# Two selective-scan image layers, then two Fourier mixing layers with FP8 FFN

A Trainium2 kernel in Tile, and a series of changes to it. Each change is traced through the code, then its result is given.

`build` runs two `vss_layer` calls and then `token_layers`, and each of the three loops over the images with `tc.For_i(0, nb, 1)`. A `vss_layer` normalises the image and projects it on TensorE, applies a depthwise convolution as nine diagonal matmuls, scans the state in chunks of 1024 with `tensor_tensor_scan`, and then normalises and projects back, with `scr` in DRAM and the SBUF tiles `u` and `y` holding what passes between its parts. `token_layers` keeps DFT tables and weights in SBUF, and for each image runs `attn` (64×64-point DFT factors as matmuls, a diagonal complex product, and the inverse) and `ffn` (FP8 matmuls) on the resident tile `t`. Every on-chip tile comes from a Tile pool whose tags have a fixed number of slots, so the SBUF pools open together must fit in an SBUF partition. Tile derives the semaphores from the tile accesses and makes a slot's next write wait for the readers of its previous tile.

## The inputs

The reference program's inputs, by name, type and shape:

~~~text
x: float32 [8, 64, 64, 96]
L0_conv_in_proj_w: float32 [384, 96]
L0_conv_conv_w: float32 [192, 1, 3, 3]
L0_conv_conv_b: float32 [192]
L0_conv_x_proj_w: float32 [4, 38, 192]
L0_conv_dt_projs_w: float32 [4, 192, 6]
L0_conv_dt_projs_b: float32 [4, 192]
L0_conv_A_logs: float32 [4, 192, 16]
L0_conv_Ds: float32 [4, 192]
L0_conv_ln_g: float32 [192]
L0_conv_ln_b: float32 [192]
L0_conv_out_proj_w: float32 [96, 192]
L1_conv_in_proj_w: float32 [384, 96]
L1_conv_conv_w: float32 [192, 1, 3, 3]
L1_conv_conv_b: float32 [192]
L1_conv_x_proj_weight: float32 [4, 38, 192]
L1_conv_dt_projs_weight: float32 [4, 192, 6]
L1_conv_dt_projs_bias: float32 [4, 192]
L1_conv_A_logs: float32 [768, 16]
L1_conv_Ds: float32 [768]
L1_conv_out_norm_g: float32 [192]
L1_conv_out_norm_b: float32 [192]
L1_conv_out_proj_w: float32 [96, 192]
L2_attn_w1: float32 [192, 96]
L2_attn_bn1_gamma: float32 [192]
L2_attn_bn1_beta: float32 [192]
L2_attn_bn1_mean: float32 [192]
L2_attn_bn1_var: float32 [192]
L2_attn_r: float32 [192, 192]
L2_attn_i: float32 [192, 192]
L2_attn_rb: float32 [192]
L2_attn_ib: float32 [192]
L2_attn_w2: float32 [96, 192]
L2_attn_bn2_gamma: float32 [96]
L2_attn_bn2_beta: float32 [96]
L2_attn_bn2_mean: float32 [96]
L2_attn_bn2_var: float32 [96]
L2_ffn_W1: float32 [384, 96]
L2_ffn_b1: float32 [384]
L2_ffn_W2: float32 [96, 384]
L2_ffn_b2: float32 [96]
L3_attn_w1: float32 [192, 96]
L3_attn_bn1_gamma: float32 [192]
L3_attn_bn1_beta: float32 [192]
L3_attn_bn1_mean: float32 [192]
L3_attn_bn1_var: float32 [192]
L3_attn_r: float32 [192, 192]
L3_attn_i: float32 [192, 192]
L3_attn_rb: float32 [192]
L3_attn_ib: float32 [192]
L3_attn_w2: float32 [96, 192]
L3_attn_bn2_gamma: float32 [96]
L3_attn_bn2_beta: float32 [96]
L3_attn_bn2_mean: float32 [96]
L3_attn_bn2_var: float32 [96]
L3_ffn_W1: float32 [384, 96]
L3_ffn_b1: float32 [384]
L3_ffn_W2: float32 [96, 384]
L3_ffn_b2: float32 [96]
~~~

## The kernel

This version passes the check below.

~~~python
from contextlib import ExitStack
import numpy as np
import concourse.bass as bass
import concourse.tile as tile
from concourse import mybir
from concourse.bass import ds, ts
from concourse.masks import make_identity
F32 = mybir.dt.float32
F16 = mybir.dt.float16
F8 = mybir.dt.float8e5
AF = mybir.ActivationFunctionType
ALU = mybir.AluOpType
PSUM = bass.MemoryType.PSUM
DRAM = bass.MemoryType.DRAM
NB = 8
HW = 64
L = HW * HW
C = 96
DI = 192
DT_ = DI - 128
NS = 16
R = 6
XR = R + 2 * NS
TB = 512
NTB = L // TB
CH = 1024
NCH = L // CH
HID = 4 * C
NHC = HID // 128
EPS = 1e-5
def rep(ap, n):
    return ap.unsqueeze(0).to_broadcast([n] + list(ap.shape))
def rsqrt(nc, wk, out, var):
    n, m = out.shape
    v = wk.tile([n, m], F32, name="rq_v")
    q = wk.tile([n, m], F32, name="rq_q", bufs=1)
    nc.vector.tensor_scalar_add(v, var, EPS)
    nc.scalar.activation(q, v, AF.Sqrt)
    nc.vector.reciprocal(out, q)
    nc.scalar.activation(q, out, AF.Square)
    nc.vector.scalar_tensor_tensor(v, v, -0.5, q, op0=ALU.mult, op1=ALU.mult)
    nc.vector.scalar_tensor_tensor(out, v, 1.5, out, op0=ALU.add, op1=ALU.mult)
def vss_layer(tc, cn, w, src, dst, scr, first, nb):
    nc = tc.nc
    with ExitStack() as ctx:
        cp = ctx.enter_context(tc.tile_pool(name="vss_c", bufs=1))
        dtw = cp.tile([2 * R, 6, 128], F32, name="dtw")
        dtb = cp.tile([128, 6], F32, name="dtb")
        amat = cp.tile([128, 6, NS], F32, name="amat")
        dsk = cp.tile([128, 6], F32, name="dsk")
        dsum = cp.tile([128, 3], F32, name="dsum")
        lng = cp.tile([128, 2], F32, name="lng")
        lnb = cp.tile([128, 2], F32, name="lnb")
        om = cp.tile([128, C], F32, name="om")
        ot = cp.tile([DT_, C], F32, name="ot")
        nc.vector.memset(dtw, 0.0)
        for j in range(2):
            for s in range(3):
                q = 3 * j + s
                parts = [(s, 0, 0, 128)] if s < 2 else [(0, 128, 0, DT_), (1, 128, DT_, DT_)]
                for d, c0, p0, n in parts:
                    k = 2 * j + d
                    r0 = R * (p0 // DT_)
                    nc.sync.dma_start(dtw[r0 : r0 + R, q, p0 : p0 + n], w["dtT"][k, :, c0 : c0 + n])
                    nc.sync.dma_start(dtb[p0 : p0 + n, q : q + 1], w["dtb"][k, c0 : c0 + n, :])
                    nc.sync.dma_start(amat[p0 : p0 + n, q, :], w["alog"][k, c0 : c0 + n, :])
                    nc.sync.dma_start(dsk[p0 : p0 + n, q : q + 1], w["ds"][k, c0 : c0 + n, :])
        nc.scalar.activation(amat, amat, AF.Exp)
        nc.vector.tensor_scalar_mul(amat, amat, -1.0)
        nc.vector.tensor_add(dsum, dsk[:, 0:3], dsk[:, 3:6])
        for t, name in ((lng, "lng"), (lnb, "lnb")):
            nc.sync.dma_start(t[:, 0:1], w[name][0:128, :])
            nc.sync.dma_start(t[0:DT_, 1:2], w[name][128:DI, :])
        nc.sync.dma_start(om, w["outT"][0:128, :])
        nc.sync.dma_start(ot, w["outT"][128:DI, :])
        with tc.For_i(0, nb, 1) as b:
            with tc.tile_pool(name="uy", bufs=1) as uy:
                u = [uy.tile([128, L], F32, name=f"u{s}") for s in range(3)]
                vss_front(tc, cn, w, src, scr, first, b, u)
                y = [uy.tile([128, L], F32, name=f"y{s}") for s in range(3)]
                vss_scan(tc, cn, scr, u, y, dtw, dtb, amat, dsum)
                res = scr["xT"] if first else src[ds(b, 1)].rearrange("o c l -> c (o l)")
                out = dst[ds(b, 1)].rearrange("o c l -> c (o l)")
                vss_back(tc, cn, scr, y, lng, lnb, om, ot, res, out)
def vss_front(tc, cn, w, src, scr, first, b, u):
    nc = tc.nc
    ident = cn["ident"]
    with ExitStack() as ctx:
        cp = ctx.enter_context(tc.tile_pool(name="fr_c", bufs=1))
        big = ctx.enter_context(tc.tile_pool(name="fr_big", bufs=1))
        wk = ctx.enter_context(tc.tile_pool(name="fr_wk", bufs=3))
        ps = ctx.enter_context(tc.tile_pool(name="fr_ps", bufs=2, space=PSUM))
        xT = big.tile([C, L], F32, name="xT")
        if first:
            xtok = big.tile([128, L // 128, C], F32, name="xtok")
            nc.sync.dma_start(
                xtok, src[ds(b, 1)].rearrange("o (i p) c -> p (o i) c", p=128)
            )
            for i in range(NTB):
                pt = ps.tile([C, TB], F32, name="pt", tag="pa")
                for t in range(4):
                    nc.tensor.transpose(pt[:, ts(t, 128)], xtok[:, 4 * i + t, :], ident)
                nc.scalar.copy(xT[:, ts(i, TB)], pt)
            nc.sync.dma_start(scr["xT"], xT)
        else:
            nc.sync.dma_start(xT, src[ds(b, 1)].rearrange("o c l -> c (o l)"))
        win = cp.tile([C, 448], F32, name="win")
        nc.sync.dma_start(win[:, 0:DI], w["inT"][:, 0:DI])
        nc.sync.dma_start(win[:, DI:256], w["inT"][:, 128:DI])
        nc.sync.dma_start(win[:, 256:448], w["inT"][:, DI : 2 * DI])
        cw = cp.tile([128, 2, 9], F32, name="cw")
        cb = cp.tile([128, 2], F32, name="cb")
        xpm = cp.tile([128, 2, 2 * XR], F32, name="xpm")
        xpt = cp.tile([128, 2 * XR], F32, name="xpt")
        nc.sync.dma_start(cw[:, 0, :], w["cw"][0:128, :])
        nc.sync.dma_start(cb[:, 0:1], w["cb"][0:128, :])
        nc.sync.dma_start(xpm, w["xpT"][0:128])
        for d in range(2):
            rows = slice(d * DT_, (d + 1) * DT_)
            nc.sync.dma_start(cw[rows, 1, :], w["cw"][128:DI, :])
            nc.sync.dma_start(cb[rows, 1:2], w["cb"][128:DI, :])
            nc.sync.dma_start(xpt[rows, :], w["xpT"][128:DI, d, :])
        diag = cp.tile([128, 2, 9, 128], F32, name="diag")
        for h in range(2):
            for t in range(9):
                nc.vector.tensor_scalar_mul(diag[:, h, t, :], ident, cw[:, h, t : t + 1])
        st = wk.tile([C, NTB, 6], F32, name="st")
        for i in range(NTB):
            nc.vector.bn_stats(st[:, i, :], xT[:, ts(i, TB)])
        mv = wk.tile([C, 2], F32, name="mv")
        nc.vector.bn_aggr(mv, st.rearrange("p a b -> p (a b)"))
        pm = ps.tile([C, 1], F32, name="pm", tag="pa")
        nc.tensor.matmul(pm, cn["grp"], mv[:, 0:1], start=True, stop=True)
        mg = wk.tile([C, 1], F32, name="mg")
        nc.vector.tensor_copy(mg, pm)
        dm = wk.tile([C, 1], F32, name="dm")
        nc.vector.tensor_sub(dm, mv[:, 0:1], mg)
        nc.vector.tensor_mul(dm, dm, dm)
        nc.vector.tensor_add(dm, dm, mv[:, 1:2])
        pv = ps.tile([C, 1], F32, name="pv", tag="pa")
        nc.tensor.matmul(pv, cn["grp"], dm, start=True, stop=True)
        rs = wk.tile([C, 1], F32, name="rs")
        rsqrt(nc, wk, rs, pv)
        xn = big.tile([C, L], F32, name="xn")
        nc.vector.tensor_scalar(xn, xT, mg, rs, op0=ALU.subtract, op1=ALU.mult)
        pad = [big.tile([128, HW + 2, HW + 2], F32, name=f"pad{h}") for h in range(2)]
        for h in range(2):
            nc.vector.memset(pad[h][:, 0, :], 0.0)
            nc.vector.memset(pad[h][:, HW + 1, :], 0.0)
            nc.vector.memset(pad[h][:, 1 : HW + 1, 0:1], 0.0)
            nc.vector.memset(pad[h][:, 1 : HW + 1, HW + 1 : HW + 2], 0.0)
        for i in range(NTB):
            cols = ts(i, TB)
            for h in range(2):
                pp = ps.tile([128, TB], F32, name="pp", tag="pa")
                nc.tensor.matmul(pp, win[:, ts(h, 128)], xn[:, cols], start=True, stop=True)
                nc.vector.tensor_copy(
                    pad[h][:, 8 * i + 1 : 8 * i + 9, 1 : HW + 1],
                    pp.rearrange("p (a b) -> p a b", b=HW),
                )
            for h, n in ((0, 128), (1, DT_)):
                pz = ps.tile([128, TB], F32, name="pz", tag="pb")
                nc.tensor.matmul(
                    pz[:n], win[:, 256 + 128 * h : 256 + 128 * h + n], xn[:, cols], start=True, stop=True
                )
                zs = wk.tile([128, TB], F32, name="zs")
                nc.scalar.activation(zs[:n], pz[:n], AF.Silu)
                nc.sync.dma_start(scr["z"][128 * h : 128 * h + n, cols], zs[:n])
        by_col = [t.rearrange("p (w h) -> p h w", w=HW) for t in u]
        for i in range(NTB):
            rows = slice(8 * i, 8 * i + 8)
            for h in range(2):
                pc = ps.tile([128, 8, HW], F32, name="pc", tag="pc")
                for t in range(9):
                    dy, dx = divmod(t, 3)
                    nc.tensor.matmul(
                        pc,
                        diag[:, h, t, :],
                        pad[h][:, 8 * i + dy : 8 * i + dy + 8, dx : dx + HW],
                        start=t == 0,
                        stop=t == 8,
                    )
                if h == 0:
                    ub = u[0][:, ts(i, TB)].rearrange("p (a b) -> p a b", b=HW)
                    nc.scalar.activation(ub, pc, AF.Silu, bias=cb[:, 0:1])
                    nc.vector.tensor_copy(by_col[1][:, rows, :], ub)
                else:
                    ub = u[2][:DT_, ts(i, TB)].rearrange("p (a b) -> p a b", b=HW)
                    nc.scalar.activation(ub, pc[:DT_], AF.Silu, bias=cb[:DT_, 1:2])
                    nc.scalar.activation(by_col[2][DT_:, rows, :], pc[DT_:], AF.Silu, bias=cb[DT_:, 1:2])
        for d in range(2):
            rows = slice(d * DT_, (d + 1) * DT_)
            for i in range(NTB):
                px = ps.tile([2 * XR, TB], F32, name="px", tag="pb")
                nc.tensor.matmul(px, xpm[:, d, :], u[d][:, ts(i, TB)], start=True, stop=False)
                nc.tensor.matmul(px, xpt[rows, :], u[2][rows, ts(i, TB)], start=False, stop=True)
                xd = wk.tile([2 * XR, TB], F32, name="xd")
                nc.vector.tensor_copy(xd, px)
                nc.sync.dma_start(scr["xd"][d, :, ts(i, TB)], xd)
def vss_scan(tc, cn, scr, u, y, dtw, dtb, amat, dsum):
    nc = tc.nc
    ident, xd = cn["ident"], scr["xd"]
    with ExitStack() as ctx:
        one = ctx.enter_context(tc.tile_pool(name="sc_1", bufs=1))
        two = ctx.enter_context(tc.tile_pool(name="sc_2", bufs=2))
        three = ctx.enter_context(tc.tile_pool(name="sc_3", bufs=3))
        ps = ctx.enter_context(tc.tile_pool(name="sc_ps", bufs=2, space=PSUM))
        for j in range(2):
            step = slice(None, None, 1 if j == 0 else -1)
            last = CH - 1 if j == 0 else 0
            order = list(range(NCH))[step]
            for s in range(3):
                q = 3 * j + s
                carry = two.tile([128, NS], F32, name="carry")
                halves = [(s, slice(0, 128))] if s < 2 else [(0, slice(0, DT_)), (1, slice(DT_, 128))]
                kr = R * len(halves)
                for c in order:
                    cols = ts(c, CH)
                    dts = two.tile([2 * R, CH], F32, name="dts")
                    for n, (d, _) in enumerate(halves):
                        nc.sync.dma_start(dts[n * R : (n + 1) * R, :], xd[d, j * XR : j * XR + R, cols])
                    pd = ps.tile([128, CH], F32, name="pd")
                    for t in range(CH // TB):
                        nc.tensor.matmul(
                            pd[:, ts(t, TB)], dtw[:kr, q, :], dts[:kr, ts(t, TB)], start=True, stop=True
                        )
                    ez = one.tile([128, CH], F32, name="ez")
                    nc.scalar.activation(ez, pd, AF.Abs, bias=dtb[:, q : q + 1])
                    rl = one.tile([128, CH], F32, name="rl")
                    nc.scalar.activation(rl, pd, AF.Relu, bias=dtb[:, q : q + 1])
                    nc.scalar.activation(ez, ez, AF.Exp, scale=-1.0)
                    dt = two.tile([128, CH], F32, name="dt")
                    nc.scalar.activation(dt, ez, AF.Ln, bias=1.0)
                    ls = one.tile([128, CH], F32, name="ls")
                    nc.vector.tensor_scalar(ls, ez, 1.0, -1.0, op0=ALU.add, op1=ALU.add)
                    nc.gpsimd.tensor_sub(ls, ez, ls)
                    nc.gpsimd.tensor_add(rl, rl, ls)
                    nc.vector.tensor_add(dt, dt, rl)
                    dtu = two.tile([128, CH], F32, name="dtu")
                    nc.vector.tensor_mul(dtu, dt, u[s][:, cols])
                    py = ps.tile([128, CH], F32, name="py")
                    for n in range(0, NS, 2):
                        bb = two.tile([128, 2, CH], F32, name="bb")
                        cc = three.tile([128, 2, CH], F32, name="cc")
                        for t, r0 in ((bb, j * XR + R + n), (cc, j * XR + R + NS + n)):
                            for d, rows in halves:
                                nc.sync.dma_start(
                                    t[rows], rep(xd[d, r0 : r0 + 2, cols], rows.stop - rows.start)
                                )
                        hh = two.tile([128, 2, CH], F32, name="hh")
                        nc.gpsimd.tensor_mul(hh, bb, dtu.unsqueeze(1).to_broadcast([128, 2, CH]))
                        for i in range(2):
                            da = three.tile([128, CH], F32, name="da")
                            nc.scalar.activation(da, dt, AF.Exp, scale=amat[:, q, n + i : n + i + 1])
                            nc.vector.tensor_tensor_scan(
                                hh[:, i, step],
                                da[:, step],
                                hh[:, i, step],
                                0.0 if c == order[0] else carry[:, n + i : n + i + 1],
                                op0=ALU.mult,
                                op1=ALU.add,
                            )
                        if c != order[-1]:
                            nc.scalar.copy(carry[:, n : n + 2], hh[:, :, last])
                        nc.vector.tensor_mul(cc, cc, hh)
                        for i in range(2):
                            for t in range(CH // TB):
                                nc.tensor.matmul(
                                    py[:, ts(t, TB)],
                                    ident,
                                    cc[:, i, ts(t, TB)],
                                    start=n + i == 0,
                                    stop=n + i == NS - 1,
                                )
                    if j == 0:
                        nc.vector.scalar_tensor_tensor(
                            y[s][:, cols], u[s][:, cols], dsum[:, s : s + 1], py, op0=ALU.mult, op1=ALU.add
                        )
                    else:
                        nc.vector.tensor_add(y[s][:, cols], y[s][:, cols], py)
def vss_back(tc, cn, scr, y, lng, lnb, om, ot, res, out):
    nc = tc.nc
    mean = cn["mean_di"]
    with ExitStack() as ctx:
        big = ctx.enter_context(tc.tile_pool(name="bk_big", bufs=1))
        wk = ctx.enter_context(tc.tile_pool(name="bk_wk", bufs=2))
        ps = ctx.enter_context(tc.tile_pool(name="bk_ps", bufs=2, space=PSUM))
        yt = big.tile([DT_, L], F32, name="yt")
        nc.sync.dma_start(yt, y[2][DT_:, :])
        halves = [
            (y[0], y[1].rearrange("p (w h) -> p h w", w=HW), 128),
            (y[2], yt.rearrange("p (w h) -> p h w", w=HW), DT_),
        ]
        for i in range(NTB):
            cols = ts(i, TB)
            xr = wk.tile([C, TB], F32, name="xr")
            nc.sync.dma_start(xr, res[:, cols])
            yb, zb = [], []
            for h, (yr, yc, n) in enumerate(halves):
                zt = wk.tile([128, TB], F32, name=f"zt{h}")
                nc.sync.dma_start(zt[:n], scr["z"][128 * h : 128 * h + n, cols])
                t = wk.tile([128, TB], F32, name=f"yb{h}")
                (nc.vector if h == 0 else nc.gpsimd).tensor_add(
                    t[:n].rearrange("p (a b) -> p a b", b=HW),
                    yr[:n, cols].rearrange("p (a b) -> p a b", b=HW),
                    yc[:, 8 * i : 8 * i + 8, :],
                )
                yb.append(t[:n])
                zb.append(zt[:n])
            pm = ps.tile([128, TB], F32, name="pm")
            nc.tensor.matmul(pm, mean, yb[0], start=True, stop=False)
            nc.tensor.matmul(pm, mean[:DT_], yb[1], start=False, stop=True)
            pv = ps.tile([128, TB], F32, name="pv")
            for h, (_, _, n) in enumerate(halves):
                nc.vector.tensor_sub(yb[h], yb[h], pm[:n])
                sq = wk.tile([128, TB], F32, name="sq")
                nc.scalar.activation(sq[:n], yb[h], AF.Square)
                nc.tensor.matmul(pv, mean[:n], sq[:n], start=h == 0, stop=h == 1)
            rs = wk.tile([128, TB], F32, name="rs")
            rsqrt(nc, wk, rs, pv)
            po = ps.tile([C, TB], F32, name="po")
            for h, (_, _, n) in enumerate(halves):
                nc.vector.tensor_mul(yb[h], yb[h], rs[:n])
                nc.scalar.activation(
                    yb[h], yb[h], AF.Identity, bias=lnb[:n, h : h + 1], scale=lng[:n, h : h + 1]
                )
                nc.gpsimd.tensor_mul(yb[h], yb[h], zb[h])
                nc.tensor.matmul(po, om if h == 0 else ot, yb[h], start=h == 0, stop=h == 1)
            nc.vector.tensor_add(xr, xr, po)
            nc.sync.dma_start(out[:, cols], xr)
def dft_tables():
    a = np.arange(64)
    t1 = 2 * np.pi * np.outer(a, a) / 64
    w1 = np.concatenate([np.cos(t1), -np.sin(t1)], 1)
    th = 2 * np.pi * ((a[:, None, None] * (a[None, :, None] + 64 * a[None, None, :])) % 4096) / 4096
    cos, sin = np.cos(th) / 64, np.sin(th) / 64
    fwd = np.concatenate(
        [np.concatenate([sin, cos, -sin], 2), np.concatenate([-cos, sin, cos], 2)], 0
    )
    gi = np.concatenate(
        [np.concatenate([np.cos(t1), np.sin(t1)], 1), np.concatenate([-np.sin(t1), np.cos(t1)], 1)], 0
    )
    ph = 2 * np.pi * ((a[:, None, None] * (a[None, :, None] + 64 * a[None, None, :])) % 4096) / 4096
    inv = np.concatenate([np.cos(ph) / 64, -np.sin(ph) / 64], 0)
    return {
        "tab_w1": w1.astype(np.float32),
        "tab_fwd": fwd.astype(np.float32),
        "tab_gi": gi.astype(np.float32),
        "tab_inv": inv.astype(np.float32),
    }
def layer_norm(nc, cn, wk, ps, t, out):
    pm = ps.tile([C, TB], F32, name="ln_pm", tag="ln")
    nc.tensor.matmul(pm, cn["mean_c"], t, start=True, stop=True)
    d = wk.tile([C, TB], F32, name="ln_d")
    nc.vector.tensor_sub(d, t, pm)
    sq = wk.tile([C, TB], F32, name="ln_sq")
    nc.scalar.activation(sq, d, AF.Square)
    pv = ps.tile([C, TB], F32, name="ln_pv", tag="ln")
    nc.tensor.matmul(pv, cn["mean_c"], sq, start=True, stop=True)
    rsqrt(nc, wk, sq, pv)
    nc.vector.tensor_tensor(out, d, sq, op=ALU.mult, saturate=False)
def load_token_layer(tc, cp, w, i):
    nc = tc.nc
    k = {}
    with tc.tile_pool(name=f"la{i}", bufs=1) as tp:
        w1 = cp.tile([C + 1, DI], F32, name=f"w1_{i}")
        bn = tp.tile([C + 1, 4, DI], F32, name="bn")
        for n, name in enumerate(("g1", "b1", "m1", "v1")):
            nc.sync.dma_start(bn[:, n, :], w[name].to_broadcast([C + 1, DI]))
        rsqrt(nc, tp, bn[:, 3, :], bn[:, 3, :])
        nc.vector.tensor_mul(bn[:, 0, :], bn[:, 0, :], bn[:, 3, :])
        nc.sync.dma_start(w1[:C, :], w["w1T"])
        nc.vector.tensor_mul(w1[:C, :], w1[:C, :], bn[:C, 0, :])
        nc.vector.tensor_mul(bn[:, 2, :], bn[:, 2, :], bn[:, 0, :])
        nc.vector.tensor_sub(w1[C : C + 1, :], bn[C : C + 1, 1, :], bn[C : C + 1, 2, :])
        k["w1"] = w1
        k["w2"] = cp.tile([C, 2, C], F32, name=f"w2_{i}")
        nc.sync.dma_start(k["w2"], w["w2T"].rearrange("(h p) o -> p h o", p=C))
        k["ri"] = cp.tile([C, 4, 2], F32, name=f"ri_{i}")
        for n, name in enumerate(("r", "i")):
            flat = w[name].rearrange("a b -> (a b)")
            for h in range(2):
                lo = h * C * (DI + 1)
                dg = flat[lo : lo + (C - 1) * (DI + 1) + 1 : DI + 1]
                nc.sync.dma_start(k["ri"][:, n, h : h + 1], dg.unsqueeze(1))
        for n, name in ((2, "rb"), (3, "ib")):
            for h in range(2):
                nc.sync.dma_start(k["ri"][:, n, h : h + 1], w[name][h * C : (h + 1) * C, :])
        b2 = cp.tile([C, 4], F32, name=f"b2_{i}")
        for n, name in enumerate(("g2", "b2", "m2", "v2")):
            nc.sync.dma_start(b2[:, n : n + 1], w[name])
        rsqrt(nc, tp, b2[:, 3:4], b2[:, 3:4])
        nc.vector.tensor_mul(b2[:, 0:1], b2[:, 0:1], b2[:, 3:4])
        nc.vector.tensor_mul(b2[:, 2:3], b2[:, 2:3], b2[:, 0:1])
        nc.vector.tensor_sub(b2[:, 1:2], b2[:, 1:2], b2[:, 2:3])
        k["s2"], k["o2"] = b2[:, 0:1], b2[:, 1:2]
        f1 = tp.tile([C, HID], F32, name="f1")
        f2 = tp.tile([128, NHC, C], F32, name="f2")
        fb = tp.tile([128, NHC + 1], F32, name="fb")
        f8 = tp.tile([128, NHC + 1], F8, name="f8")
        nc.sync.dma_start(f1, w["F1T"])
        nc.sync.dma_start(f2, w["F2T"].rearrange("(k p) o -> p k o", p=128))
        k["F1"] = cp.tile([C, HID], F8, name=f"F1_{i}")
        k["F2"] = cp.tile([128, NHC, C], F8, name=f"F2_{i}")
        nc.vector.tensor_copy(k["F1"], f1, saturate=False)
        nc.vector.tensor_copy(k["F2"], f2, saturate=False)
        nc.vector.memset(fb, 0.0)
        for n in range(NHC):
            nc.sync.dma_start(fb[:, n : n + 1], w["fb1"][n * 128 : (n + 1) * 128, :])
        nc.sync.dma_start(fb[:C, NHC : NHC + 1], w["fb2"])
        nc.vector.tensor_copy(f8, fb, saturate=False)
        k["fb"] = cp.tile([128, NHC + 1], F32, name=f"fb_{i}")
        nc.vector.tensor_copy(k["fb"], f8)
    return k
def attn(tc, cn, tab, k, t):
    nc = tc.nc
    with ExitStack() as ctx:
        big = ctx.enter_context(tc.tile_pool(name="at_big", bufs=1))
        wk = ctx.enter_context(tc.tile_pool(name="at_wk", bufs=2))
        ps = ctx.enter_context(tc.tile_pool(name="at_ps", bufs=2, space=PSUM))
        ln = big.tile([C + 1, L], F32, name="ln", tag="lt")
        nc.vector.memset(ln[C : C + 1, :], 1.0)
        for i in range(NTB):
            layer_norm(nc, cn, wk, ps, t[:, ts(i, TB)], ln[:C, ts(i, TB)])
        by_n2 = ln.rearrange("p (a b) -> p b a", b=64)
        x1 = big.tile([128, 64, DI], F32, name="x1", tag="xz")
        for hf in range(2):
            h = big.tile([64, 64, C], F32, name="h")
            for g in range(8):
                pw = ps.tile([64, 2, 512], F32, name="pw", tag="p2")
                for m in range(8):
                    nc.tensor.matmul(
                        pw[:, m // 4, (m % 4) * C : (m % 4 + 1) * C],
                        by_n2[:, 8 * g + m, :],
                        k["w1"][:, hf * C : (hf + 1) * C],
                        start=True,
                        stop=True,
                    )
                nc.scalar.activation(
                    h[:, 8 * g : 8 * g + 8, :].rearrange("p (a b) c -> p a (b c)", a=2),
                    pw[:, :, : 4 * C],
                    AF.Relu,
                )
            for g in range(C // 16):
                pf = ps.tile([128, 16, 64], F32, name="pf", tag="p2")
                for m in range(16):
                    for ri in range(2):
                        nc.tensor.matmul(
                            pf[64 * ri : 64 * ri + 64, m, :],
                            h[:, :, 16 * g + m],
                            tab["w1"][:, ts(ri, 64)],
                            start=True,
                            stop=True,
                        )
                c0 = hf * C + 16 * g
                eng = nc.vector.tensor_copy if g % 2 else nc.scalar.copy
                eng(x1[:, :, c0 : c0 + 16], pf.rearrange("p c k -> p k c"))
        tt = big.tile([128, 64, C], F32, name="tt", tag="lt")
        for g in range(16):
            po = ps.tile([128, 4, C], F32, name="po", tag="p1")
            sp = []
            for hf in range(2):
                pq = ps.tile([C, 4, 256], F32, name="pq", tag="p2")
                for m in range(4):
                    nc.tensor.matmul(
                        pq[:, m, :DI],
                        x1[:, 4 * g + m, hf * C : (hf + 1) * C],
                        tab["fwd"][:, 4 * g + m, :],
                        start=True,
                        stop=True,
                    )
                sv = wk.tile([C, 4, 128], F32, name="sv", bufs=3)
                for ri in range(2):
                    nc.scalar.activation(
                        sv[:, :, ts(ri, 64)],
                        pq[:, :, ts(ri, 64)],
                        AF.Identity,
                        bias=k["ri"][:, 2 + ri, hf : hf + 1],
                        scale=k["ri"][:, 1, hf : hf + 1],
                    )
                nc.vector.scalar_tensor_tensor(
                    sv, pq[:, :, 64:DI], k["ri"][:, 0, hf : hf + 1], sv, op0=ALU.mult, op1=ALU.add
                )
                nc.gpsimd.tensor_scalar_max(sv, sv, 0.0)
                sp.append(sv)
            for m in range(4):
                for hf in range(2):
                    nc.tensor.matmul(
                        po[:, m, :], sp[hf][:, m, :], k["w2"][:, hf, :], start=hf == 0, stop=hf == 1
                    )
            (nc.vector.tensor_copy if g % 2 else nc.scalar.copy)(tt[:, 4 * g : 4 * g + 4, :], po)
        z = big.tile([128, 64, C], F32, name="z", tag="xz")
        for g in range(C // 16):
            pf = ps.tile([128, 16, 64], F32, name="pg", tag="p2")
            for m in range(16):
                for ri in range(2):
                    nc.tensor.matmul(
                        pf[64 * ri : 64 * ri + 64, m, :],
                        tt[:, :, 16 * g + m],
                        tab["gi"][:, ts(ri, 64)],
                        start=True,
                        stop=True,
                    )
            eng = nc.vector.tensor_copy if g % 2 else nc.scalar.copy
            eng(z[:, :, 16 * g : 16 * g + 16], pf.rearrange("p o n -> p n o"))
        t_n = t.rearrange("p (a b) -> p a b", b=64)
        for g in range(4):
            pi = ps.tile([C, 16, 64], F32, name="pi", tag="p2")
            for m in range(16):
                nc.tensor.matmul(
                    pi[:, m, :], z[:, 16 * g + m, :], tab["inv"][:, 16 * g + m, :], start=True, stop=True
                )
            ob = wk.tile([C, 64, 16], F32, name="ob", bufs=1)
            nc.scalar.activation(
                ob, pi.rearrange("p b a -> p a b"), AF.Identity, bias=k["o2"], scale=k["s2"]
            )
            tg = t_n[:, :, 16 * g : 16 * g + 16]
            nc.vector.tensor_add(tg, tg, ob)
def ffn(tc, cn, k, t, out):
    nc = tc.nc
    with ExitStack() as ctx:
        wk = ctx.enter_context(tc.tile_pool(name="ff_wk", bufs=3))
        ps = ctx.enter_context(tc.tile_pool(name="ff_ps", bufs=2, space=PSUM))
        for i in range(NTB):
            tb = t[:, ts(i, TB)]
            xq = wk.tile([C, TB], F8, name="xq")
            layer_norm(nc, cn, wk, ps, tb, xq)
            hq = wk.tile([128, NHC, TB], F8, name="hq")
            for n in range(NHC):
                ph = ps.tile([128, TB], F32, name="ph")
                nc.tensor.matmul(ph, k["F1"][:, ts(n, 128)], xq, start=True, stop=True)
                ha = wk.tile([128, TB], F16, name="ha")
                nc.scalar.copy(ha, ph)
                nc.vector.tensor_scalar(ha, ha, k["fb"][:, n : n + 1], 0.0, op0=ALU.add, op1=ALU.max)
                nc.vector.tensor_copy(hq[:, n, :], ha, saturate=False)
            py = ps.tile([C, TB], F32, name="py")
            for n in range(NHC):
                nc.tensor.matmul(py, k["F2"][:, n, :], hq[:, n, :], start=n == 0, stop=n == NHC - 1)
            ya = wk.tile([C, TB], F16, name="ya")
            nc.scalar.copy(ya, py)
            nc.vector.tensor_scalar_add(ya, ya, k["fb"][:C, NHC : NHC + 1])
            nc.gpsimd.tensor_add(tb, tb, ya)
            if out is not None:
                pt = ps.tile([128, 4, C], F32, name="pt", tag="ln")
                for m in range(4):
                    nc.tensor.transpose(pt[:, m, :], tb[:, ts(m, 128)], cn["ident"][:C, :C])
                to = wk.tile([128, 4, C], F32, name="to")
                nc.scalar.copy(to, pt)
                nc.sync.dma_start(out[:, 4 * i : 4 * i + 4, :], to)
def token_layers(tc, cn, tabs, ws, src, dst, nb):
    nc = tc.nc
    with tc.tile_pool(name="tk_c", bufs=1) as cp:
        tab = {}
        for name, shape in (
            ("w1", [64, 128]),
            ("fwd", [128, 64, DI]),
            ("gi", [128, 128]),
            ("inv", [128, 64, 64]),
        ):
            tab[name] = cp.tile(shape, F32, name=f"tab_{name}")
            nc.sync.dma_start(tab[name], tabs[f"tab_{name}"])
        ks = [load_token_layer(tc, cp, w, i) for i, w in enumerate(ws)]
        with tc.For_i(0, nb, 1) as b:
            with tc.tile_pool(name="tk_t", bufs=1) as tp:
                t = tp.tile([C, L], F32, name="t")
                nc.sync.dma_start(t, src[ds(b, 1)].rearrange("o c l -> c (o l)"))
                out = dst[ds(b, 1)].rearrange("o (i p) c -> p (o i) c", p=128)
                for i, k in enumerate(ks):
                    attn(tc, cn, tab, k, t)
                    ffn(tc, cn, k, t, out if i == len(ks) - 1 else None)
def build(tc, a, out, nb=NB):
    nc = tc.nc
    with ExitStack() as ctx:
        ctx.enter_context(nc.allow_non_contiguous_dma(reason="diagonals of two small matrices"))
        dp = ctx.enter_context(tc.tile_pool(name="dram", bufs=1, space=DRAM))
        scr = {
            "xT": dp.tile([C, L], F32, name="s_xT"),
            "z": dp.tile([DI, L], F32, name="s_z"),
            "xd": dp.tile([2, 2 * XR, L], F32, name="s_xd"),
        }
        x1 = dp.tile([nb, C, L], F32, name="s_x1")
        x2 = dp.tile([nb, C, L], F32, name="s_x2")
        cp = ctx.enter_context(tc.tile_pool(name="const", bufs=1))
        cn = {}
        cn["ident"] = cp.tile([128, 128], F32, name="ident")
        make_identity(nc, cn["ident"])
        cn["mean_di"] = cp.tile([128, 128], F32, name="mean_di")
        nc.vector.memset(cn["mean_di"], 1.0 / DI)
        cn["mean_c"] = cp.tile([C, C], F32, name="mean_c")
        nc.vector.memset(cn["mean_c"], 1.0 / C)
        cn["grp"] = cp.tile([C, C], F32, name="grp")
        nc.sync.dma_start(cn["grp"], a["tab_grp"])
        def part(p):
            return {n[len(p) :]: v for n, v in a.items() if n.startswith(p)}
        vss_layer(tc, cn, part("L0_"), a["x"], x1, scr, True, nb)
        vss_layer(tc, cn, part("L1_"), x1, x2, scr, False, nb)
        token_layers(tc, cn, a, [part("L2_"), part("L3_")], x2, out, nb)
def lay_out(inputs):
    i = {k: np.asarray(v) for k, v in inputs.items()}
    a = {"x": i["x"].reshape(i["x"].shape[0], L, C)}
    for p, names in (
        ("L0_", ("x_proj_w", "dt_projs_w", "dt_projs_b", "ln_g", "ln_b")),
        ("L1_", ("x_proj_weight", "dt_projs_weight", "dt_projs_bias", "out_norm_g", "out_norm_b")),
    ):
        g = lambda n: i[f"{p}conv_{n}"]
        xp, dw, db, lg, lb = (g(n) for n in names)
        a[p + "inT"] = g("in_proj_w").T
        a[p + "cw"] = g("conv_w").reshape(DI, 9)
        a[p + "cb"] = g("conv_b").reshape(DI, 1)
        a[p + "xpT"] = xp.reshape(2, 2, XR, DI).transpose(3, 1, 0, 2).reshape(DI, 2, 2 * XR)
        a[p + "dtT"] = dw.transpose(0, 2, 1)
        a[p + "dtb"] = db.reshape(4, DI, 1)
        a[p + "alog"] = g("A_logs").reshape(4, DI, NS)
        a[p + "ds"] = g("Ds").reshape(4, DI, 1)
        a[p + "lng"] = lg.reshape(DI, 1)
        a[p + "lnb"] = lb.reshape(DI, 1)
        a[p + "outT"] = g("out_proj_w").T
    for p in ("L2_", "L3_"):
        g = lambda n: i[f"{p}attn_{n}"]
        f = lambda n: i[f"{p}ffn_{n}"]
        a[p + "w1T"], a[p + "w2T"] = g("w1").T, g("w2").T
        a[p + "r"], a[p + "i"] = g("r"), g("i")
        for s, n in (("g", "gamma"), ("b", "beta"), ("m", "mean"), ("v", "var")):
            a[p + s + "1"] = g(f"bn1_{n}").reshape(1, DI)
            a[p + s + "2"] = g(f"bn2_{n}").reshape(C, 1)
        a[p + "rb"], a[p + "ib"] = g("rb").reshape(DI, 1), g("ib").reshape(DI, 1)
        a[p + "F1T"], a[p + "F2T"] = f("W1").T, f("W2").T
        a[p + "fb1"], a[p + "fb2"] = f("b1").reshape(HID, 1), f("b2").reshape(C, 1)
    a.update(dft_tables())
    grp = np.arange(C) // 3
    a["tab_grp"] = ((grp[:, None] == grp[None, :]) / 3.0).astype(np.float32)
    return {k: np.ascontiguousarray(v) for k, v in a.items()}
def kernel(**inputs):
    import concourse.bacc as bacc
    from concourse.bass_utils import run_bass_kernel_spmd
    nc = bacc.Bacc("TRN2", target_bir_lowering=False, num_devices=1)
    laid = lay_out(inputs)
    arrays = {f"in_{n}": v for n, v in laid.items()}
    a = {
        n: nc.dram_tensor(f"in_{n}", v.shape, mybir.dt.from_np(v.dtype), kind="ExternalInput").ap()
        for n, v in laid.items()
    }
    out = nc.dram_tensor("out", (NB, L, C), F32, kind="ExternalOutput").ap()
    with tile.TileContext(nc) as tc:
        build(tc, a, out)
    r = run_bass_kernel_spmd(nc, [arrays], core_ids=[0])
    return r.results[0]["out"].reshape(NB, HW, HW, C)
~~~

## The check

Each version is built for the chip and then run in the instruction-level simulator with its race detector on. The run must end, and the outputs must be finite and agree with the reference within bounds. A version can fail by a data race (a PSUM bank conflict among them), a semaphore race, a deadlock, NaN or inf, wrong values, a read of memory that it has not written, or a refusal by the build. The simulator fills memory that was never written with NaN and refuses most reads of bytes that still belong to an earlier tile. Tile gives a tile its slot at its first write; tiles of one tag take their slots in the order in which the code first writes them, while other ready work may be reordered; a deadlock over slots is found when the kernel is built.

## Change 1, to the kernel above

~~~diff
--- before.py
+++ after.py
@@ -84,7 +84,7 @@
                 vss_back(tc, cn, scr, y, lng, lnb, om, ot, res, out)
 def vss_front(tc, cn, w, src, scr, first, b, u):
     nc = tc.nc
-    ident = cn["ident"]
+    ident, eps = cn["ident"], cn["eps"]
     with ExitStack() as ctx:
         cp = ctx.enter_context(tc.tile_pool(name="fr_c", bufs=1))
         big = ctx.enter_context(tc.tile_pool(name="fr_big", bufs=1))
@@ -140,7 +140,8 @@
         pv = ps.tile([C, 1], F32, name="pv", tag="pa")
         nc.tensor.matmul(pv, cn["grp"], dm, start=True, stop=True)
         rs = wk.tile([C, 1], F32, name="rs")
-        rsqrt(nc, wk, rs, pv)
+        nc.scalar.activation(rs, pv, AF.Sqrt, bias=eps[:C])
+        nc.vector.reciprocal(rs, rs)
         xn = big.tile([C, L], F32, name="xn")
         nc.vector.tensor_scalar(xn, xT, mg, rs, op0=ALU.subtract, op1=ALU.mult)
         pad = [big.tile([128, HW + 2, HW + 2], F32, name=f"pad{h}") for h in range(2)]
@@ -280,7 +281,7 @@
                         nc.vector.tensor_add(y[s][:, cols], y[s][:, cols], py)
 def vss_back(tc, cn, scr, y, lng, lnb, om, ot, res, out):
     nc = tc.nc
-    mean = cn["mean_di"]
+    eps, mean = cn["eps"], cn["mean_di"]
     with ExitStack() as ctx:
         big = ctx.enter_context(tc.tile_pool(name="bk_big", bufs=1))
         wk = ctx.enter_context(tc.tile_pool(name="bk_wk", bufs=2))
@@ -317,7 +318,8 @@
                 nc.scalar.activation(sq[:n], yb[h], AF.Square)
                 nc.tensor.matmul(pv, mean[:n], sq[:n], start=h == 0, stop=h == 1)
             rs = wk.tile([128, TB], F32, name="rs")
-            rsqrt(nc, wk, rs, pv)
+            nc.scalar.activation(rs, pv, AF.Sqrt, bias=eps)
+            nc.vector.reciprocal(rs, rs)
             po = ps.tile([C, TB], F32, name="po")
             for h, (_, _, n) in enumerate(halves):
                 nc.vector.tensor_mul(yb[h], yb[h], rs[:n])
@@ -348,6 +350,16 @@
         "tab_gi": gi.astype(np.float32),
         "tab_inv": inv.astype(np.float32),
     }
+def rsqrt(nc, cn, wk, out, var):
+    n, m = out.shape
+    v = wk.tile([n, m], F32, name="rq_v")
+    q = wk.tile([n, m], F32, name="rq_q", bufs=1)
+    nc.vector.tensor_scalar_add(v, var, EPS)
+    nc.scalar.activation(q, v, AF.Sqrt)
+    nc.vector.reciprocal(out, q)
+    nc.scalar.activation(q, out, AF.Square)
+    nc.vector.scalar_tensor_tensor(v, v, -0.5, q, op0=ALU.mult, op1=ALU.mult)
+    nc.vector.scalar_tensor_tensor(out, v, 1.5, out, op0=ALU.add, op1=ALU.mult)
 def layer_norm(nc, cn, wk, ps, t, out):
     pm = ps.tile([C, TB], F32, name="ln_pm", tag="ln")
     nc.tensor.matmul(pm, cn["mean_c"], t, start=True, stop=True)
@@ -357,9 +369,9 @@
     nc.scalar.activation(sq, d, AF.Square)
     pv = ps.tile([C, TB], F32, name="ln_pv", tag="ln")
     nc.tensor.matmul(pv, cn["mean_c"], sq, start=True, stop=True)
-    rsqrt(nc, wk, sq, pv)
+    rsqrt(nc, cn, wk, sq, pv)
     nc.vector.tensor_tensor(out, d, sq, op=ALU.mult, saturate=False)
-def load_token_layer(tc, cp, w, i):
+def load_attn(tc, cn, cp, w, i):
     nc = tc.nc
     k = {}
     with tc.tile_pool(name=f"la{i}", bufs=1) as tp:
@@ -367,7 +379,8 @@
         bn = tp.tile([C + 1, 4, DI], F32, name="bn")
         for n, name in enumerate(("g1", "b1", "m1", "v1")):
             nc.sync.dma_start(bn[:, n, :], w[name].to_broadcast([C + 1, DI]))
-        rsqrt(nc, tp, bn[:, 3, :], bn[:, 3, :])
+        nc.scalar.activation(bn[:, 3, :], bn[:, 3, :], AF.Sqrt, bias=cn["eps"][: C + 1])
+        nc.vector.reciprocal(bn[:, 3, :], bn[:, 3, :])
         nc.vector.tensor_mul(bn[:, 0, :], bn[:, 0, :], bn[:, 3, :])
         nc.sync.dma_start(w1[:C, :], w["w1T"])
         nc.vector.tensor_mul(w1[:C, :], w1[:C, :], bn[:C, 0, :])
@@ -389,7 +402,8 @@
         b2 = cp.tile([C, 4], F32, name=f"b2_{i}")
         for n, name in enumerate(("g2", "b2", "m2", "v2")):
             nc.sync.dma_start(b2[:, n : n + 1], w[name])
-        rsqrt(nc, tp, b2[:, 3:4], b2[:, 3:4])
+        nc.scalar.activation(b2[:, 3:4], b2[:, 3:4], AF.Sqrt, bias=cn["eps"][:C])
+        nc.vector.reciprocal(b2[:, 3:4], b2[:, 3:4])
         nc.vector.tensor_mul(b2[:, 0:1], b2[:, 0:1], b2[:, 3:4])
         nc.vector.tensor_mul(b2[:, 2:3], b2[:, 2:3], b2[:, 0:1])
         nc.vector.tensor_sub(b2[:, 1:2], b2[:, 1:2], b2[:, 2:3])
@@ -559,7 +573,7 @@
         ):
             tab[name] = cp.tile(shape, F32, name=f"tab_{name}")
             nc.sync.dma_start(tab[name], tabs[f"tab_{name}"])
-        ks = [load_token_layer(tc, cp, w, i) for i, w in enumerate(ws)]
+        ks = [load_attn(tc, cn, cp, w, i) for i, w in enumerate(ws)]
         with tc.For_i(0, nb, 1) as b:
             with tc.tile_pool(name="tk_t", bufs=1) as tp:
                 t = tp.tile([C, L], F32, name="t")
@@ -568,7 +582,7 @@
                 for i, k in enumerate(ks):
                     attn(tc, cn, tab, k, t)
                     ffn(tc, cn, k, t, out if i == len(ks) - 1 else None)
-def build(tc, a, out, nb=NB):
+def build(tc, a, out, nb=NB, stages=3):
     nc = tc.nc
     with ExitStack() as ctx:
         ctx.enter_context(nc.allow_non_contiguous_dma(reason="diagonals of two small matrices"))
@@ -584,6 +598,8 @@
         cn = {}
         cn["ident"] = cp.tile([128, 128], F32, name="ident")
         make_identity(nc, cn["ident"])
+        cn["eps"] = cp.tile([128, 1], F32, name="eps")
+        nc.vector.memset(cn["eps"], EPS)
         cn["mean_di"] = cp.tile([128, 128], F32, name="mean_di")
         nc.vector.memset(cn["mean_di"], 1.0 / DI)
         cn["mean_c"] = cp.tile([C, C], F32, name="mean_c")
@@ -593,8 +609,11 @@
         def part(p):
             return {n[len(p) :]: v for n, v in a.items() if n.startswith(p)}
         vss_layer(tc, cn, part("L0_"), a["x"], x1, scr, True, nb)
-        vss_layer(tc, cn, part("L1_"), x1, x2, scr, False, nb)
-        token_layers(tc, cn, a, [part("L2_"), part("L3_")], x2, out, nb)
+        if stages > 1:
+            vss_layer(tc, cn, part("L1_"), x1, x2, scr, False, nb)
+        if stages > 2:
+            token_layers(tc, cn, a, [part("L2_"), part("L3_")], x2, out, nb)
+    return x1, x2
 def lay_out(inputs):
     i = {k: np.asarray(v) for k, v in inputs.items()}
     a = {"x": i["x"].reshape(i["x"].shape[0], L, C)}
~~~

The change adds a constant tile `eps`, replaces four `rsqrt` calls with `AF.Sqrt` plus `reciprocal`, adds a second `rsqrt` definition taking `cn`, renames `load_token_layer`, and gives `build` a `stages` argument. Two things are to be checked: whether the scales computed without the refinement step keep the outputs within bounds, and whether every remaining `rsqrt` call matches the definition bound when it runs.

The old helper took `AF.Sqrt` of the variance plus `EPS`, its reciprocal, and one Newton step. The new lines compute the same root with `eps` as the activation's bias, then `reciprocal`, without that step. `eps` is a [128, 1] tile filled whole in `build` before any layer, and its slices of 96, 97 and 128 rows match the operands. The Trainium skill's page "ScalarE: Activation LUTs" gives `sqrt` a measured worst error of 58 ULP on [1,2), about 7e-6 relative. `layer_norm`, which produces the FP8 tile `xq`, keeps its Newton step. An error of that order leaves the scales accurate, though the page measures `sqrt` in no other binade.

`def rsqrt(nc, cn, wk, out, var):` comes later in the module, so it is the binding when `kernel` runs. The one call left, `rsqrt(nc, cn, wk, sq, pv)`, passes five arguments in that order.

In `attn` the pools hold 1.78 (`const`, with 32 bytes for `eps`), 69.5, 16, 96 and 24 KiB, which is 207.28 KiB of about 208. `build(tc, a, out)` leaves `stages=3`, so all layers are emitted.

Verdict: it passes the check.

Result: the version passed the check.

## Change 2, to the kernel above

~~~diff
--- before.py
+++ after.py
@@ -510,7 +510,7 @@
                 nc.tensor.matmul(
                     pi[:, m, :], z[:, 16 * g + m, :], tab["inv"][:, 16 * g + m, :], start=True, stop=True
                 )
-            ob = wk.tile([C, 64, 16], F32, name="ob", bufs=1)
+            ob = wk.tile([C, 64, 16], F32, name="ob")
             nc.scalar.activation(
                 ob, pi.rearrange("p b a -> p a b"), AF.Identity, bias=k["o2"], scale=k["s2"]
             )
~~~

The change drops `bufs=1` from the tile `ob` in `attn`, so that `ob` takes the two buffers of the pool `at_wk`. Two things are to be checked: whether `at_wk` fits in an SBUF partition beside `at_big`, `tk_t`, `tk_c` and `const`, and whether each `tensor_add` into `tg` reads the `ob` written for its own `g`.

`const` holds 512 + 512 + 384 + 384 bytes, 1.75 KiB per partition. `tk_c` holds `tab_fwd` at 48 KiB, `tab_inv` at 16 KiB, two tables of 0.5 KiB and 2.25 KiB for each of two layers, which is 69.5 KiB. `tk_t` holds `t`, 16 KiB. `at_big` holds tag `lt` at 24 KiB, tag `xz` at 48 KiB and `h` at 24 KiB, 96 KiB. The sum is 183.25 KiB. The Trainium skill's page "SBUF — State Buffer" gives about 208 KiB usable, so less than 25 KiB remains for `at_wk`.

In `at_wk`, `ln_d`, `ln_sq` and `rq_v` take 2 × 2 KiB each, `rq_q` 2 KiB and `sv` 3 × 2 KiB, 20 KiB in all. `ob` is 64 × 16 × 4 bytes, 4 KiB, and now has two slots. The pool needs 28 KiB.

The second place holds: `g` = 2 takes the slot of `g` = 0, and Tile makes its activation wait for the earlier `tensor_add`. The pool itself cannot be placed, so the build stops before any instruction runs.

Verdict: the build refuses it.

Result: the version was refused by the build.

~~~text
ValueError: Not enough space for pool "at_wk" with 28 kb per partition, max_allocated=0 in MemoryType.SB. There was 24.59375 kb per partition left
  Pool allocated at kernel.py:419
  line 645, in kernel: build(tc, a, out)
  line 573, in build: with ExitStack() as ctx:
~~~

## Change 3, on top of change 1

~~~diff
--- before.py
+++ after.py
@@ -30,18 +30,9 @@
 EPS = 1e-5
 def rep(ap, n):
     return ap.unsqueeze(0).to_broadcast([n] + list(ap.shape))
-def rsqrt(nc, wk, out, var):
-    n, m = out.shape
-    v = wk.tile([n, m], F32, name="rq_v")
-    q = wk.tile([n, m], F32, name="rq_q", bufs=1)
-    nc.vector.tensor_scalar_add(v, var, EPS)
-    nc.scalar.activation(q, v, AF.Sqrt)
-    nc.vector.reciprocal(out, q)
-    nc.scalar.activation(q, out, AF.Square)
-    nc.vector.scalar_tensor_tensor(v, v, -0.5, q, op0=ALU.mult, op1=ALU.mult)
-    nc.vector.scalar_tensor_tensor(out, v, 1.5, out, op0=ALU.add, op1=ALU.mult)
 def vss_layer(tc, cn, w, src, dst, scr, first, nb):
     nc = tc.nc
+    ident, eps = cn["ident"], cn["eps"]
     with ExitStack() as ctx:
         cp = ctx.enter_context(tc.tile_pool(name="vss_c", bufs=1))
         dtw = cp.tile([2 * R, 6, 128], F32, name="dtw")
@@ -353,7 +344,7 @@
 def rsqrt(nc, cn, wk, out, var):
     n, m = out.shape
     v = wk.tile([n, m], F32, name="rq_v")
-    q = wk.tile([n, m], F32, name="rq_q", bufs=1)
+    q = wk.tile([n, m], F32, name="rq_q")
     nc.vector.tensor_scalar_add(v, var, EPS)
     nc.scalar.activation(q, v, AF.Sqrt)
     nc.vector.reciprocal(out, q)
~~~

The change deletes the first `rsqrt` definition, binds `ident` and `eps` in `vss_layer`, and drops `bufs=1` from `rq_q` in the remaining `rsqrt`. Two things are to be checked: whether every call of `rsqrt` fits the definition that remains, and whether the pools open in `attn` fit in an SBUF partition with `rq_q` at the buffer count of `at_wk`.

`def rsqrt(nc, cn, wk, out, var):` is the only definition left, and `rsqrt(nc, cn, wk, sq, pv)` in `layer_norm` is its only caller, with five arguments in that order. The new locals in `vss_layer` read keys that `build` sets before it calls the layer. The first place holds.

`layer_norm` runs inside `attn` with `wk` bound to `at_wk`, whose default is `bufs=2`. Each [96, 512] F32 tile takes 2 KiB per partition, so `ln_d`, `ln_sq`, `rq_v` and now `rq_q` take 4 KiB each, 16 KiB. `sv` has three slots of 2 KiB and `ob` one of 4 KiB. The pool needs 26 KiB.

Already open are `const` at 1.78 KiB, `tk_c` at 69.5 KiB (64 KiB of it `tab_fwd` and `tab_inv`), `tk_t` at 16 KiB and `at_big` at 24 + 48 + 24 = 96 KiB, 183.28 KiB together. The Trainium skill's page "SBUF — State Buffer" gives about 208 KiB usable, which leaves less than 25 KiB. `at_wk` does not fit, and the build refuses the kernel.

Verdict: the build refuses it.

Result: the version was refused by the build.

~~~text
ValueError: Not enough space for pool "at_wk" with 26 kb per partition, max_allocated=0 in MemoryType.SB. There was 24.5625 kb per partition left
  Pool allocated at kernel.py:424
  line 655, in kernel: build(tc, a, out)
  line 578, in build: with ExitStack() as ctx:
~~~

## Change 4, on top of change 1

~~~diff
--- before.py
+++ after.py
@@ -30,18 +30,9 @@
 EPS = 1e-5
 def rep(ap, n):
     return ap.unsqueeze(0).to_broadcast([n] + list(ap.shape))
-def rsqrt(nc, wk, out, var):
-    n, m = out.shape
-    v = wk.tile([n, m], F32, name="rq_v")
-    q = wk.tile([n, m], F32, name="rq_q", bufs=1)
-    nc.vector.tensor_scalar_add(v, var, EPS)
-    nc.scalar.activation(q, v, AF.Sqrt)
-    nc.vector.reciprocal(out, q)
-    nc.scalar.activation(q, out, AF.Square)
-    nc.vector.scalar_tensor_tensor(v, v, -0.5, q, op0=ALU.mult, op1=ALU.mult)
-    nc.vector.scalar_tensor_tensor(out, v, 1.5, out, op0=ALU.add, op1=ALU.mult)
 def vss_layer(tc, cn, w, src, dst, scr, first, nb):
     nc = tc.nc
+    ident, eps = cn["ident"], cn["eps"]
     with ExitStack() as ctx:
         cp = ctx.enter_context(tc.tile_pool(name="vss_c", bufs=1))
         dtw = cp.tile([2 * R, 6, 128], F32, name="dtw")
@@ -524,7 +515,7 @@
                 nc.tensor.matmul(
                     pi[:, m, :], z[:, 16 * g + m, :], tab["inv"][:, 16 * g + m, :], start=True, stop=True
                 )
-            ob = wk.tile([C, 64, 16], F32, name="ob", bufs=1)
+            ob = wk.tile([C, 64, 16], F32, name="ob")
             nc.scalar.activation(
                 ob, pi.rearrange("p b a -> p a b"), AF.Identity, bias=k["o2"], scale=k["s2"]
             )
~~~

The change deletes the first `rsqrt` definition, binds `ident` and `eps` in `vss_layer`, and drops `bufs=1` from `ob` in `attn`. Two things are to be checked: whether the SBUF pools open together in `attn` fit in a partition with `ob` at the buffer count of `at_wk`, and whether every call of `rsqrt` fits the definition that remains.

`ob` in `attn` is [96, 64, 16] in F32, 4 KiB per partition, and without its own count it takes the two slots that `at_wk` sets with `bufs=2`, 8 KiB. Beside it `ln_d`, `ln_sq` and `rq_v` take 4 KiB each, `rq_q` with `bufs=1` takes 2 KiB, and `sv` with `bufs=3` takes 6 KiB. `at_wk` needs 28 KiB.

The pools opened earlier are still held: `const` 1.78 KiB including the padded `eps`, `tk_c` 69.5 KiB, `tk_t` 16 KiB, and `at_big` 96 KiB, made of 24 for tag `lt`, 48 for tag `xz` and 24 for `h`. That is 183.28 KiB. A trn2 partition has 224 KiB, of which 16 KiB is DMA scratch, so less than 25 KiB of the remaining 208 is free. The first place breaks.

The calls are sound: `layer_norm` makes the only one, `rsqrt(nc, cn, wk, sq, pv)`, and its five arguments fit the five parameters of the surviving definition. The build stops when it must place `at_wk`.

Verdict: the build refuses it.

Result: the version was refused by the build.

~~~text
ValueError: Not enough space for pool "at_wk" with 28 kb per partition, max_allocated=0 in MemoryType.SB. There was 24.5625 kb per partition left
  Pool allocated at kernel.py:424
  line 655, in kernel: build(tc, a, out)
  line 578, in build: with ExitStack() as ctx:
~~~
